# A change to a kernel

A Trainium2 kernel in raw Bass. Each change is traced through the code before it is run; then its result is given, and at the end why.

## The inputs

From the reference program:

~~~python
kernel_name = 'mk_conv_attn_hybrid_d2_conv_nchw128_r4_524494'
~~~

The reference program's inputs, by name, type and shape:

~~~text
x: float32 [8, 32, 16, 16]
L0_conv_w_off: float32 [18, 32, 3, 3]
L0_conv_b_off: float32 [18]
L0_conv_w_dcn: float32 [32, 32, 3, 3]
L1_attn_v_matrix: float32 [4, 8, 1, 32, 32]
L1_attn_q_matrix: float32 [4, 8, 1, 32, 32]
L1_ffn_gate_w: float32 [16, 32]
L1_ffn_gate_b: float32 [16]
L1_ffn_weight1: float32 [16, 33, 128]
L1_ffn_weight2: float32 [16, 129, 32]
~~~

## The kernel

This version passes the check below. Parts that the changes do not touch are left out, as marked.

~~~python
from contextlib import ExitStack
import numpy as np
import concourse.bass as bass
from concourse import mybir
F32 = mybir.dt.float32
ACT = mybir.ActivationFunctionType
ALU = mybir.AluOpType
AX = mybir.AxisListType
B, C, H, W = 8, 32, 16, 16
T = H * W
TAPS, KS = 9, 3
LAYERS, HEADS = 4, 8
E, HID, TOPK = 16, 128, 8
EPS = 1e-5
P = 128
GB = P // C
G = B // GB
PAIRS = GB // 2
BR = 4
BLOCKS = H // BR
BP = BR * W
UNITS = PAIRS * BLOCKS
WR = P // W
DENSE_ROWS = (0, WR)
LOCAL_ROWS = tuple(min(max(BR * j - 2, 0), H - WR) for j in range(BLOCKS))
NW = len(LOCAL_ROWS)
OC = 2 * TAPS
HATS = {"local": 4, "dense": 2}
RING = 3
def constants():
# ... lines 31 to 49 left out
    t["image_expert"] = np.tile(img[:, None] == np.arange(GB), (1, E))
# ... lines 51 to 56 left out
FIRST = ("identity", "pick_offsets")
def build(nc, ap):
# ... lines 59 to 61 left out
    with ExitStack() as ctx:
        def sb(name, shape):
            return ctx.enter_context(nc.sbuf_tensor(name, shape, F32))
        def sem(name):
            return ctx.enter_context(nc.semaphore(name))
        table = sb("table", [P, all_w])
        at = {}
        o = 0
        for n in list(FIRST) + [n for n in consts if n not in FIRST]:
            at[n] = table[:, o:o + consts[n].shape[1]]
            o += consts[n].shape[1]
        ident = at["identity"]
        same_image3 = at["same_image"].rearrange("p (b c) -> p b c", b=GB)
        x_in = [sb(f"x_in{g}", [P, T]) for g in range(G)]
        w_off = sb("w_off", [P, TAPS, GB * OC])
        b_off = sb("b_off", [P, 1])
        w_k47 = sb("w_k47", [P, 2, C])
        w_k8 = sb("w_k8", [P, P])
        q_t = sb("q_t", [P, LAYERS, HEADS * C])
        v_t = sb("v_t", [P, LAYERS, HEADS, C])
        v_d = sb("v_d", [P, LAYERS, HEADS, P])
        gate_w = sb("gate_w", [P, G, P])
        gate_b = sb("gate_b", [E, T])
# ... lines 85 to 100 left out
        is_near = ctx.enter_context(nc.sbuf_tensor("is_near", [1, 1], mybir.dt.int32))
        hat_y = sb("hat_y", [P, G, UNITS * TAPS * H])
        hat_x = sb("hat_x", [P, G, UNITS * TAPS * W])
        hats = sb("hats", [P, 2 * TAPS * T])
        wts = sb("wts", [P, 2, BLOCKS * TAPS * 2 * P])
        samp = sb("samp", [P, 2, 2, T])
        samp8 = sb("samp8", [P, T])
        x1 = [sb(f"x1_{g}", [P, T]) for g in range(G)]
        ln_sq = [sb(f"ln_sq{g}", [P, T]) for g in range(G)]
        ln_s = sb("ln_s", [P, 2, 7, G, 2 * GB])
        z_t = [[sb(f"z_t{n}_{g}", [P, 2, P]) for g in range(G)] for n in range(2)]
        z = [[sb(f"z{n}_{g}", [P, T]) for g in range(G)] for n in range(2)]
        gram = [sb(f"gram{g}", [P, P]) for g in range(G)]
        qg = [sb(f"qg{g}", [P, HEADS * C]) for g in range(G)]
        part = [sb(f"part{g}", [P, P]) for g in range(G)]
        step = [sb(f"step{g}", [P, P]) for g in range(G)]
        ga = [sb(f"ga{g}", [P, P]) for g in range(G)]
        x2 = [sb(f"x2_{g}", [P, T]) for g in range(G)]
        logit_r = sb("logit_r", [P, T])
        top = sb("top", [P, TOPK])
        neg_max = sb("neg_max", [P, 1])
        prob = sb("prob", [P, T])
        prob_s = sb("prob_s", [P, 2])
        chosen = sb("chosen", [P, T])
        route = sb("route", [P, T])
        route_t = sb("route_t", [P, 2, P])
        pool_d = sb("pool_d", [P, G, GB * E])
        pool_e = sb("pool_e", [P, E, B])
        hid = sb("hid", [P, P])
        ex_all = sb("ex_all", [P, 4, C])
        ex = sb("ex", [P, C])
        ex_d = sb("ex_d", [P, B, C])
        y = [sb(f"y{g}", [P, T]) for g in range(G)]
        bank = [ctx.enter_context(nc.psum_tensor(f"bank{i}", [P, 512], F32)) for i in range(8)]
        ring = bank[:RING]
        smp_ps = [bank[3], bank[4]]
        s8_ps = bank[5]
        conv_ps = bank[6]
        tok_ps = [bank[7], bank[6]]
        chain_ps = [bank[5], bank[4]]
        ch_ps = [bank[3], bank[2]]
        logit_ps = [bank[0], bank[1]]
        route_ps = [bank[1], bank[5]]
        pool_ps = [bank[4], bank[7]]
        warm_ps = bank[7]
        s = {n: sem(n) for n in (
            "x0_in", "x1_in", "tab0_in", "tab1_in", "woff_in", "wk_in", "qv_in", "ffn_in",
            "warm_set", "eps_set", "pad_set", "gn_var", "gn_std", "pad_done", "gn_done", "off_mm", "off_done", "gnt_mm",
            "gnt_done", "offt_mm", "offt_done", "dist_x", "abs_x", "hat_x", "dist_y", "abs_y", "hat_y", "near_n",
            "near_mm", "near_done", "vd_done", "prod", "tr_bank", "evac", "smp_mm", "smp0_done", "smp1_done",
            "s8_done", "conv_mm", "co_mm", "x1_done",
            "lg_mm", "top_done", "prob_done", "route_done", "rt_mm", "rt_done",
            "pl_mm", "pl_done", "sp_mm", "sp_done", "hid_mm", "hid_done", "ex_mm", "ex_done",
            "y_mm", "y_done", "out_done", "dve", "act")}
        for n in ("ln_mm", "ln_sq", "ln_var", "ln_std", "zt_done", "z_tr", "z_done", "gram_mm", "gram_done",
                  "qg_mm", "qg_done", "part_mm", "part_done", "step_mm", "step_done", "ga_mm", "ga_done",
                  "move_mm", "move_done", "next_mm", "att_mm", "x2_done"):
            s[n] = [sem(f"{n}{g}") for g in range(G)]
        block = ctx.enter_context(nc.Block())
        def windows(mode, j):
            return (j,) if mode == "local" else (0, NW - 1)
        def hats_of(mode, u):
            size = TAPS * P * len(windows(mode, 0))
            at_u = u % HATS[mode] * size
            return hats[:, at_u:at_u + size]
        def banks(mode, n, j):
            nw = len(windows(mode, 0))
            return n * TAPS * nw * BLOCKS // 4 + -(-TAPS * nw * (j + 1) // 4)
        PN = G * PAIRS
        U = PN * BLOCKS
        @block.sync
# ... lines 172 to 191 left out
        FFN_IN = 16 * 6
        PARTS = ((0, (0,)), (0, (1,)), (1, (0, 1)))
        def part_of(buf, k):
            g, pairs = PARTS[k]
            size = BLOCKS * TAPS * W
            return buf[:, g, pairs[0] * size:(pairs[-1] + 1) * size]
        def distance_x(eng, k):
            g, pairs = PARTS[k]
            n = len(pairs) * BLOCKS
            o = off_t[:, g, pairs[0] * BLOCKS * TAPS:(pairs[-1] + 1) * BLOCKS * TAPS, 1]
            eng.tensor_tensor(
                part_of(hat_x, k).rearrange("p (u n) -> p u n", u=n).rearrange("p u (k q) -> p u k q", k=TAPS),
                at["dx_base"].rearrange("p (k q) -> p k q", k=TAPS).unsqueeze(1).broadcast_to([P, n, TAPS, W]),
                o.rearrange("p (u k) -> p u k", k=TAPS).unsqueeze(3).broadcast_to([P, n, TAPS, W]),
                ALU.add).then_inc(s["dist_x"], 1)
        def distance_y(eng, k):
            g, pairs = PARTS[k]
            n = len(pairs)
            o = off_t[:, g, pairs[0] * BLOCKS * TAPS:(pairs[-1] + 1) * BLOCKS * TAPS, 0]
            eng.tensor_tensor(
                part_of(hat_y, k).rearrange("p (r n) -> p r n", r=n).rearrange("p r (u q) -> p r u q", q=H),
                at["dy_base"].rearrange("p (u q) -> p u q", q=H).unsqueeze(1).broadcast_to([P, n, BLOCKS * TAPS, H]),
                o.rearrange("p (r u) -> p r u", r=n).unsqueeze(3).broadcast_to([P, n, BLOCKS * TAPS, H]),
                ALU.add).then_inc(s["dist_y"], 1)
        @block.gpsimd
        def _(pool):
# ... lines 218 to 229 left out
            for l in range(LAYERS):
                pool.tensor_tensor(v_d[:, l].rearrange("p h (b c) -> p h b c", b=GB),
                                   v_t[:, l].unsqueeze(2).broadcast_to([P, HEADS, GB, C]),
                                   same_image3.unsqueeze(1).broadcast_to([P, HEADS, GB, C]),
                                   ALU.mult).then_inc(s["vd_done"], 1)
        @block.vector
        def _(dve):
            count = [0]
            def link(ins):
                count[0] += 1
                ins.then_inc(s["dve"], 1)
                dve.wait_ge(s["dve"], count[0])
            def newton(r, v, tmp, final, signal):
                link(dve.scalar_tensor_tensor(out=tmp, in0=r, scalar=-0.5, in1=r, op0=ALU.mult, op1=ALU.mult))
                link(dve.tensor_tensor(tmp, tmp, v, ALU.mult))
                ins = dve.scalar_tensor_tensor(out=final, in0=tmp, scalar=1.5, in1=r, op0=ALU.add, op1=ALU.mult)
                link(ins) if signal is None else ins.then_inc(signal, 1)
            def group_norm(g):
                dve.wait_ge(s["x0_in"] if g == 0 else s["x1_in"], 16)
                link(dve.bn_stats(gn_stats[:, g, :], x_in[g][:]))
                r = gn_r
# ... lines 251 to 257 left out
                dve.tensor_scalar(gn_pad[g][:, 1:H + 1, 1:W + 1], x_in[g][:].rearrange("p (h w) -> p h w", h=H),
                                  gn_mv[:, g, 0:1], r[:, g, 4:5], ALU.subtract, ALU.mult).then_inc(s["pad_done"], 1)
            def largest(g):
                dve.wait_ge(s["off_done"], g + 1)
                link(dve.tensor_reduce(near_max[:, g:g + 1], off[g][:], AX.X, ALU.max, apply_absolute_value=True))
            def count_near():
                dve.tensor_scalar(near_max[:], near_max[:], 1.0, 0.0, ALU.is_le, ALU.add,
                                  accum_out=near_n[:]).then_inc(s["near_n"], 1)
            def decide():
                dve.wait_ge(s["near_mm"], 1)
                dve.tensor_scalar(is_near[:], bank[6][0:1, 0:1], float(G * GB * TAPS), None,
                                  ALU.is_ge).then_inc(s["near_done"], 1)
            def hat(buf, k, absd, done):
                dve.wait_ge(s[absd], k + 1)
                d = part_of(buf, k)
                dve.tensor_scalar(d, d, 1.0, 1.0, ALU.min, ALU.subtract).then_inc(s[done], 1)
            def product(mode, u):
                nr, g, v = WR if mode == "local" else H, u // UNITS, u % UNITS
                if u in (0, BLOCKS, UNITS):
                    part = (0, BLOCKS, UNITS).index(u)
                    dve.wait_ge(s["hat_x"], part + 1)
                    dve.wait_ge(s["hat_y"], part + 1)
                old = u - HATS[mode]
                if old >= 0:
                    dve.wait_ge(s["tr_bank"], banks(mode, old // BLOCKS, old % BLOCKS))
                r0 = LOCAL_ROWS[v % BLOCKS] if mode == "local" else 0
                hy = hat_y[:, g, v * TAPS * H:(v + 1) * TAPS * H].rearrange("p (k q) -> p k q", k=TAPS)[:, :, r0:r0 + nr]
                hx = hat_x[:, g, v * TAPS * W:(v + 1) * TAPS * W].rearrange("p (k q) -> p k q", k=TAPS)
                out = hats_of(mode, u).rearrange("p (k m) -> p k m", k=TAPS).rearrange("p k (r q) -> p k r q", q=W)
                for taps in ((slice(0, 4), slice(4, TAPS)) if u == 0 else (slice(0, TAPS),)):
                    n = taps.stop - taps.start
                    dve.tensor_tensor(out[:, taps], hy[:, taps].unsqueeze(3).broadcast_to([P, n, nr, W]),
                                      hx[:, taps].unsqueeze(2).broadcast_to([P, n, nr, W]),
                                      ALU.mult).then_inc(s["prod"], 1)
            def sampled(n):
                dve.wait_ge(s["smp_mm"], n + 1)
                if n >= 1:
                    dve.wait_ge(s["conv_mm"], n)
                dve.tensor_copy(samp[:, 0].rearrange("p k t -> p (k t)"), smp_ps[0][:]).then_inc(s["smp0_done"], 1)
            def x1_sum(g):
                dve.wait_ge(s["co_mm"], g + 1)
                dve.tensor_tensor(x1[g][:], conv_ps[:, 0:T], x_in[g][:], ALU.add).then_inc(s["x1_done"], 1)
            def convolve(mode):
                for u in range(U):
                    product(mode, u)
                    n, j = divmod(u, BLOCKS)
                    if j == 2 and n >= 1:
                        sampled(n - 1)
                    if u == 2:
                        hat(hat_x, 1, "abs_x", "hat_x")
                    if u == 3:
                        hat(hat_y, 1, "abs_y", "hat_y")
                    if u == BLOCKS + 1:
                        hat(hat_x, 2, "abs_x", "hat_x")
                    if u == BLOCKS + 3:
                        hat(hat_y, 2, "abs_y", "hat_y")
                    if u == UNITS + 3:
                        x1_sum(0)
                    if u == UNITS + 6:
                        ln_variance(0, 0)
                    if u == UNITS + 7:
                        ln_scale(0, 0)
                gram_start(0)
                sampled(PN - 1)
                x1_sum(G - 1)
            seg = lambda a: a.rearrange("p (s c) -> p s c", c=C)
            def ln_variance(n, g):
                st = lambda k: ln_s[:, n, k, g, :]
                dve.wait_ge(s["ln_sq"][g], n + 1)
                dve.tensor_reduce(st(1), seg(ln_sq[g][:]), AX.X, ALU.add).then_inc(s["ln_var"][g], 1)
            def ln_scale(n, g):
                st = lambda k: ln_s[:, n, k, g, :]
                dve.wait_ge(s["ln_var"][g], n + 1)
                link(dve.tensor_scalar(st(2), st(1), 1.0 / C, EPS, ALU.mult, ALU.add))
                dve.wait_ge(s["ln_std"][g], n + 1)
                link(dve.reciprocal(st(4), st(3)))
                newton(st(4), st(2), st(5), st(6), None)
                dve.tensor_tensor(seg(z_t[n][g][:].rearrange("p h q -> p (h q)")), seg(tok_ps[g][:, 0:T]),
                                  st(6).unsqueeze(2).broadcast_to([P, 2 * GB, C]), ALU.mult).then_inc(s["zt_done"][g], 1)
            def gram_start(g):
                dve.wait_ge(s["gram_mm"][g], 1)
                dve.tensor_tensor(gram[g][:], tok_ps[g][:, 0:P], at["same_image"], ALU.mult).then_inc(s["gram_done"][g], 1)
            def chain_part(l, g):
                dve.wait_ge(s["part_mm"][g], l + 1)
                dve.scalar_tensor_tensor(out=part[g][:], in0=chain_ps[g][:, 0:P], scalar=1.0 / (T * HEADS),
                                         in1=at["first_identity"], op0=ALU.mult, op1=ALU.add).then_inc(s["part_done"][g], 1)
            def chain_step(l, g):
                dve.wait_ge(s["step_mm"][g], l + 1)
                dve.tensor_tensor(step[g][:], chain_ps[g][:, P:2 * P], at["same_image"],
                                  ALU.mult).then_inc(s["step_done"][g], 1)
            def chain_next(l, g):
                dve.wait_ge(s["next_mm"][g], l + 1)
                dve.tensor_copy(gram[g][:], chain_ps[g][:, 3 * P:4 * P]).then_inc(s["gram_done"][g], 1)
            def x2_sum(g):
                dve.wait_ge(s["att_mm"][g], 1)
                dve.tensor_tensor(x2[g][:], ch_ps[g][:, 0:T], x1[g][:], ALU.add).then_inc(s["x2_done"][g], 1)
            def experts():
                logit = logit_ps[0][:, 0:T]
                dve.wait_ge(s["lg_mm"], 1)
                dve.max(top[:], logit).then_inc(s["top_done"], 1)
                dve.wait_ge(s["top_done"], 1)
                dve.tensor_scalar(neg_max[:], top[:, 0:1], -1.0, None, ALU.mult).then_inc(s["top_done"], 1)
                link(dve.match_replace(logit_r[:], top[:], logit, -3.0e38))
                link(dve.tensor_tensor(chosen[:], logit, logit_r[:], ALU.not_equal))
                dve.wait_ge(s["prob_done"], 1)
                link(dve.reciprocal(prob_s[:, 1:2], prob_s[:, 0:1]))
                for h in range(2):
                    q = slice(h * P, (h + 1) * P)
                    dve.scalar_tensor_tensor(out=route[:, q], in0=prob[:, q], scalar=prob_s[:, 1:2], in1=chosen[:, q],
                                             op0=ALU.mult, op1=ALU.mult).then_inc(s["route_done"], 1)
                for g in range(G):
                    dve.wait_ge(s["pl_mm"], g + 1)
                    dve.tensor_tensor(pool_d[:, g], pool_ps[g][:, 0:GB * E], at["image_expert"],
                                      ALU.mult).then_inc(s["pl_done"], 1)
                dve.wait_ge(s["sp_mm"], 1)
                dve.tensor_tensor(pool_e[:].rearrange("p e (g b) -> p g e b", g=G),
                                  bank[5][:, 0:P].rearrange("p (g n) -> p g n", g=G)
                                  .rearrange("p g (e b) -> p g e b", e=E),
                                  at["quarter_expert"].unsqueeze(1).unsqueeze(3).broadcast_to([P, G, E, GB]),
                                  ALU.mult).then_inc(s["sp_done"], 1)
                dve.wait_ge(s["ex_mm"], 1)
                link(dve.tensor_tensor(ex_all[:], bank[7][:, 0:P].rearrange("p (e o) -> p e o", e=4),
                                       at["own_expert"].unsqueeze(2).broadcast_to([P, 4, C]), ALU.mult))
                link(dve.tensor_reduce(ex[:], ex_all[:].rearrange("p e o -> p o e"), AX.X, ALU.add))
                for g in range(G):
                    b = slice(g * GB, (g + 1) * GB)
                    dve.tensor_tensor(ex_d[:, b], ex[:].unsqueeze(1).broadcast_to([P, GB, C]),
                                      at["own_image"][:, b].unsqueeze(2).broadcast_to([P, GB, C]),
                                      ALU.mult).then_inc(s["ex_done"], 1)
                for g in range(G):
                    dve.wait_ge(s["y_mm"], g + 1)
# ... lines 389 to 398 left out
            hat(hat_x, 0, "abs_x", "hat_x")
            hat(hat_y, 0, "abs_y", "hat_y")
            largest(1)
            count_near()
            decide()
            dve.wait_ge(s["near_done"], 1)
            near_flag = dve.value_load(is_near[0:1, 0:1], min_val=0, max_val=1)
            links = count[0]
            with dve.If(near_flag):
                convolve("local")
            count[0] = links
            with dve.Else():
                convolve("dense")
            chain_part(0, 0)
            chain_step(0, 0)
            ln_variance(0, 1)
            ln_scale(0, 1)
            gram_start(1)
            chain_part(1, 0)
            for l in range(1, LAYERS):
                chain_step(l, 0)
                chain_part(l - 1, 1)
                if l == LAYERS - 1:
                    x2_sum(0)
                chain_step(l - 1, 1)
                chain_next(l - 1, 1)
                if l < LAYERS - 1:
                    chain_part(l + 1, 0)
            ln_variance(1, 0)
            ln_scale(1, 0)
            chain_part(LAYERS - 1, 1)
            chain_step(LAYERS - 1, 1)
            x2_sum(1)
            ln_variance(1, 1)
            ln_scale(1, 1)
            dve.wait_ge(s["ffn_in"], FFN_IN)
            experts()
        @block.scalar
        def _(act):
            act.dma_start(w_off[:], ap["w_off"]).then_inc(s["woff_in"], 16)
            act.wait_ge(s["eps_set"], 1)
            act.activation(prob[:, 0:1], eps[:, 0:1], ACT.Sqrt).then_inc(s["act"], 1)
            def group_norm(g):
                act.wait_ge(s["gn_var"], g + 1)
                act.activation(gn_r[:, g, 1:2], gn_mv[:, g, 1:2], ACT.Sqrt, bias=eps[:, 0:1]).then_inc(s["gn_std"], 1)
            def contiguous(g):
                act.wait_ge(s["pad_done"], g + 1)
                act.copy(gn[g][:].rearrange("p (h w) -> p h w", h=H),
                         gn_pad[g][:, 1:H + 1, 1:W + 1]).then_inc(s["gn_done"], 1)
            def offsets(g):
                act.wait_ge(s["off_mm"], g + 1)
                if g == 0:
                    act.wait_ge(s["woff_in"], 32)
                act.activation(off[g][:], bank[g][0:GB * OC, 0:T], ACT.Identity,
                               bias=b_off[0:GB * OC, 0:1]).then_inc(s["off_done"], 1)
            def windows_t(g):
                act.wait_ge(s["gnt_mm"], g + 1)
                act.copy(gn_t[g][:].rearrange("p w q -> p (w q)"), bank[2 + g][:]).then_inc(s["gnt_done"], 1)
            def magnitude(buf, k, dist, absd):
                act.wait_ge(s[dist], k + 1)
                d = part_of(buf, k)
                act.activation(d, d, ACT.Abs).then_inc(s[absd], 1)
            def sampled(n):
                act.wait_ge(s["smp_mm"], n + 1)
                if n >= 1:
                    act.wait_ge(s["conv_mm"], n)
                act.copy(samp[:, 1].rearrange("p k t -> p (k t)"), smp_ps[1][:]).then_inc(s["smp1_done"], 1)
                g, pr = divmod(n, PAIRS)
                if pr == PAIRS - 1:
                    if g:
                        act.wait_ge(s["co_mm"], g)
                    act.copy(samp8[:], s8_ps[:, 0:T]).then_inc(s["s8_done"], 1)
            def convolve(mode):
                nw = len(windows(mode, 0))
                per = TAPS * BLOCKS * nw // 4
                for n in range(PN):
                    if n >= 2:
                        act.wait_ge(s["smp_mm"], n - 1)
                    for i in range(per):
                        if n >= 1 and i == 2 * TAPS * nw // 4:
                            sampled(n - 1)
                        if n == PN - 1 and i == TAPS * nw // 4:
                            ln_square(0, 0)
                        if n == PN - 1 and i == 3 * TAPS * nw // 4:
                            ln_root(0, 0)
                        if n == 0 and i == 3 * TAPS * nw // 4:
                            magnitude(hat_x, 2, "dist_x", "abs_x")
                        if n == 1 and i == 2 * TAPS * nw // 4:
                            magnitude(hat_y, 2, "dist_y", "abs_y")
                        f = n * per + i
                        act.wait_ge(s["tr_bank"], f + 1)
                        act.copy(wts[:, n % 2, 512 * i:512 * i + 512], ring[f % RING][:]).then_inc(s["evac"], 1)
                sampled(PN - 1)
            def ln_square(n, g):
                act.wait_ge(s["ln_mm"][g], n + 1)
                act.activation(ln_sq[g][:], tok_ps[g][:, 0:T], ACT.Square).then_inc(s["ln_sq"][g], 1)
            def ln_root(n, g):
                act.wait_ge(s["ln_var"][g], n + 1)
                act.activation(ln_s[:, n, 3, g, :], ln_s[:, n, 1, g, :], ACT.Sqrt, bias=eps[:, 0:1],
                               scale=1.0 / C).then_inc(s["ln_std"][g], 1)
            def z_copy(n, g):
                act.wait_ge(s["z_tr"][g], n + 1)
                act.copy(z[n][g][:], (ch_ps, tok_ps)[n][g][:, 0:T]).then_inc(s["z_done"][g], 1)
            def chain_heads(l, g):
                act.wait_ge(s["qg_mm"][g], l + 1)
                act.copy(qg[g][:], tok_ps[g][:, 0:HEADS * C]).then_inc(s["qg_done"][g], 1)
            def chain_gram(l, g):
                act.wait_ge(s["ga_mm"][g], l + 1)
                act.copy(ga[g][:], chain_ps[g][:, 2 * P:3 * P]).then_inc(s["ga_done"][g], 1)
            def chain_next(l, g):
                act.wait_ge(s["next_mm"][g], l + 1)
                act.copy(gram[g][:], chain_ps[g][:, 3 * P:4 * P]).then_inc(s["gram_done"][g], 1)
            def chain_move(l, g):
                act.wait_ge(s["move_mm"][g], l + 1)
                act.copy(z[0][g][:], ch_ps[g][:, 0:T]).then_inc(s["move_done"][g], 1)
            for g in range(G):
                group_norm(g)
            for g in range(G):
                contiguous(g)
            offsets(0)
            magnitude(hat_x, 0, "dist_x", "abs_x")
            magnitude(hat_y, 0, "dist_y", "abs_y")
            offsets(1)
            windows_t(0)
            windows_t(1)
            magnitude(hat_x, 1, "dist_x", "abs_x")
            magnitude(hat_y, 1, "dist_y", "abs_y")
            act.wait_ge(s["offt_mm"], 2)
            act.copy(off_t[:, 1].rearrange("p u a -> p (u a)"), bank[5][:, 0:UNITS * OC]).then_inc(s["offt_done"], 1)
            act.wait_ge(s["near_done"], 1)
            near_flag = act.value_load(is_near[0:1, 0:1], min_val=0, max_val=1)
            with act.If(near_flag):
                convolve("local")
            with act.Else():
                convolve("dense")
            chain_heads(0, 0)
            z_copy(0, 0)
            ln_square(0, 1)
            chain_gram(0, 0)
            ln_root(0, 1)
            chain_next(0, 0)
            chain_move(0, 0)
            chain_heads(1, 0)
            z_copy(0, 1)
            for l in range(1, LAYERS):
                chain_heads(l - 1, 1)
                if l < LAYERS - 1:
                    chain_gram(l, 0)
                    chain_next(l, 0)
                chain_gram(l - 1, 1)
                if l < LAYERS - 1:
                    chain_move(l, 0)
                    chain_heads(l + 1, 0)
                    chain_move(l - 1, 1)
            ln_square(1, 0)
            ln_root(1, 0)
            chain_heads(LAYERS - 1, 1)
            chain_move(LAYERS - 2, 1)
            z_copy(1, 0)
            ln_square(1, 1)
            ln_root(1, 1)
            act.wait_ge(s["act"], 1)
            act.activation(prob[:, 0:1], eps[:, 0:1], ACT.Exp).then_inc(s["act"], 1)
            z_copy(1, 1)
            act.wait_ge(s["ffn_in"], FFN_IN)
            act.wait_ge(s["lg_mm"], 2)
            act.wait_ge(s["top_done"], 2)
            act.wait_ge(s["act"], 2)
            act.activation(prob[:], logit_ps[1][:, 0:T], ACT.Exp, bias=neg_max[:, 0:1],
                           accum_out=prob_s[:, 0:1]).then_inc(s["prob_done"], 1)
            for h in range(2):
                act.wait_ge(s["rt_mm"], h + 1)
                act.copy(route_t[:, h, :], route_ps[h][:, 0:P]).then_inc(s["rt_done"], 1)
            act.wait_ge(s["hid_mm"], 1)
            act.activation(hid[:], bank[6][:, 0:P], ACT.Gelu).then_inc(s["hid_done"], 1)
        @block.tensor
        def _(pe):
            def keep_busy(n):
                pe.wait_ge(s["warm_set"], 1)
                for _ in range(n):
                    pe.matmul(warm_ps[:, 0:T], warm[:, 0:P], warm[:], start=True, stop=True)
            def fill(n, out):
                for _ in range(n):
                    pe.matmul(out[:, 0:P // 2], warm[:, 0:P], warm[:, 0:P // 2], start=True, stop=True)
            def offsets(g, taps):
                pe.wait_ge(s["pad_done"], g + 1)
                if g == 0:
                    pe.wait_ge(s["woff_in"], 32)
                for t in taps:
                    dy, dx = divmod(t, KS)
                    mm = pe.matmul(bank[g][0:GB * OC, 0:T], w_off[:, t, :], gn_pad[g][:, dy:dy + H, dx:dx + W],
                                   start=(t == 0), stop=(t == TAPS - 1))
                if t == TAPS - 1:
                    mm.then_inc(s["off_mm"], 1)
            def windows_t(g):
                pe.wait_ge(s["gn_done"], g + 1)
                for w, r in enumerate(LOCAL_ROWS):
                    mm = pe.transpose(bank[2 + g][:, w * P:(w + 1) * P], gn[g][:, r * W:(r + WR) * W], ident)
                mm.then_inc(s["gnt_mm"], 1)
            def offsets_t(g):
                pe.wait_ge(s["off_done"], g + 1)
                if g == 0:
                    pe.wait_ge(s["tab0_in"], 16)
                out = bank[4 + g][:, 0:UNITS * OC].rearrange("p (r j c) -> p r j c", r=PAIRS, j=BLOCKS)
                pick = at["pick_offsets"][0:GB * OC].rearrange("p (r i c) -> p r i c", r=PAIRS, i=2)
                for j in range(BLOCKS):
                    for i in range(2):
                        mm = pe.matmul(out[i * BP:(i + 1) * BP, :, j, :], off[g][:, j * BP:(j + 1) * BP],
                                       pick[:, :, i, :], start=True, stop=True)
                mm.then_inc(s["offt_mm"], 1)
            def count_near():
                pe.wait_ge(s["tab1_in"], 16)
                pe.wait_ge(s["near_n"], 1)
                pe.matmul(bank[6][0:1, 0:1], near_n[:], at["row_channels"][0:GB * OC, :], start=True,
                          stop=True).then_inc(s["near_mm"], 1)
            def transposes(mode, u, half):
                n, j = divmod(u, BLOCKS)
                nw = len(windows(mode, 0))
                per = TAPS * BLOCKS * nw // 4
                pe.wait_ge(s["prod"], half + 1 if u == 0 else u + 2)
                for i in (range(4 * nw), range(4 * nw, TAPS * nw))[half]:
                    slot = j * TAPS * nw + i
# ... lines 621 to 650 left out
            def contract(n):
                g, pr = divmod(n, PAIRS)
                if n == 0:
                    pe.wait_ge(s["wk_in"], 32)
                if pr == 0 and g:
                    pe.wait_ge(s["x1_done"], g)
                pe.wait_ge(s["smp0_done"], n + 1)
                pe.wait_ge(s["smp1_done"], n + 1)
                for k in range(2):
                    for i in range(2):
                        b = 2 * pr + i
                        mm = pe.matmul(conv_ps[b * C:(b + 1) * C, 0:T], w_k47[:, k, :], samp[:, i, k, :],
                                       start=(k == 0), stop=False, tile_position=(0, b * C), skip_group_check=True)
                mm.then_inc(s["conv_mm"], 1)
                if pr == PAIRS - 1:
                    pe.wait_ge(s["s8_done"], g + 1)
                    pe.matmul(conv_ps[:, 0:T], w_k8[:], samp8[:], start=False, stop=True,
                              skip_group_check=True).then_inc(s["co_mm"], 1)
            def convolve(mode):
                pe.wait_ge(s["gnt_done"], G)
                for u in range(U):
                    transposes(mode, u, 0)
                    transposes(mode, u, 1)
                    if u > BLOCKS and u % BLOCKS == 2:
                        contract(u // BLOCKS - 1)
                    if u >= 2:
                        sample(mode, u - 2, 0)
                        sample(mode, u - 2, 1)
                    if u == UNITS + 3:
                        center(0, 0)
                for u in range(U - 2, U):
                    for i in range(2):
                        sample(mode, u, i)
                    if u == U - 2:
                        gram_start(0)
                pe.wait_ge(s["qv_in"], 32)
                chain_heads(0, 0)
                contract(PN - 1)
            def center(n, g):
                src = (x1, x2)[n]
                if n == 0:
                    pe.wait_ge(s["x1_done"], g + 1)
                else:
                    pe.wait_ge(s["x2_done"][g], 1)
                for h in range(2):
                    mm = pe.matmul(tok_ps[g][:, h * P:(h + 1) * P], src[g][:, h * P:(h + 1) * P], at["center"],
                                   start=True, stop=True)
                mm.then_inc(s["ln_mm"][g], 1)
            def gram_start(g):
                pe.wait_ge(s["zt_done"][g], 1)
                for h in range(2):
                    mm = pe.matmul(tok_ps[g][:, 0:P], z_t[0][g][:, h, :], z_t[0][g][:, h, :], start=(h == 0), stop=(h == 1))
                mm.then_inc(s["gram_mm"][g], 1)
            def z_back(n, g):
                pe.wait_ge(s["zt_done"][g], n + 1)
                for h in range(2):
                    mm = pe.transpose((ch_ps, tok_ps)[n][g][:, h * P:(h + 1) * P], z_t[n][g][:, h, :], ident)
                mm.then_inc(s["z_tr"][g], 1)
            def chain_heads(l, g):
                pe.wait_ge(s["gram_done"][g], l + 1)
                pe.matmul(tok_ps[g][:, 0:HEADS * C], gram[g][:], q_t[:, l, :], start=True, stop=True).then_inc(s["qg_mm"][g], 1)
            def chain_part(l, g):
                pe.wait_ge(s["qg_done"][g], l + 1)
                pe.wait_ge(s["vd_done"], l + 1)
                for k in range(HEADS // 4):
                    for r in range(4):
                        h = 4 * k + r
                        mm = pe.matmul(chain_ps[g][r * C:(r + 1) * C, 0:P], qg[g][:, h * C:(h + 1) * C], v_d[:, l, h, :],
                                       start=(k == 0), stop=(k == HEADS // 4 - 1), tile_position=(0, r * C),
                                       skip_group_check=True)
                mm.then_inc(s["part_mm"][g], 1)
            def chain_step(l, g):
                pe.wait_ge(s["part_done"][g], l + 1)
                pe.matmul(chain_ps[g][:, P:2 * P], at["spread"], part[g][:], start=True, stop=True).then_inc(s["step_mm"][g], 1)
            def chain_gram(l, g):
                pe.wait_ge(s["step_done"][g], l + 1)
                pe.matmul(chain_ps[g][:, 2 * P:3 * P], gram[g][:], step[g][:], start=True,
                          stop=True).then_inc(s["ga_mm"][g], 1)
            def chain_move(l, g, half):
                if l:
                    pe.wait_ge(s["move_done"][g], l)
                else:
                    pe.wait_ge(s["z_done"][g], 1)
                q = slice(half * P, (half + 1) * P)
                mm = pe.matmul(ch_ps[g][:, q], step[g][:], z[0][g][:, q], start=True, stop=True)
                if half == 1:
                    mm.then_inc(s["move_mm"][g], 1)
            def chain_next(l, g):
                pe.wait_ge(s["ga_done"][g], l + 1)
                pe.matmul(chain_ps[g][:, 3 * P:4 * P], step[g][:], ga[g][:], start=True, stop=True).then_inc(s["next_mm"][g], 1)
            def attend(g):
                pe.wait_ge(s["step_done"][g], LAYERS)
                pe.wait_ge(s["move_done"][g], LAYERS - 1)
                pe.matmul(ch_ps[g][:, 0:T], step[g][:], z[0][g][:], start=True, stop=True).then_inc(s["att_mm"][g], 1)
            def gate_start():
                pe.wait_ge(s["ffn_in"], FFN_IN)
                pe.wait_ge(s["z_done"][0], 2)
                for m in range(2):
                    pe.matmul(logit_ps[m][:, 0:T], at["expert_columns"][0:E, :], gate_b[:], start=True, stop=False)
                    pe.matmul(logit_ps[m][:, 0:T], gate_w[:, 0, :], z[1][0][:], start=False, stop=False)
            def experts():
                pe.wait_ge(s["z_done"][1], 2)
                for m in range(2):
                    pe.matmul(logit_ps[m][:, 0:T], gate_w[:, 1, :], z[1][1][:], start=False,
                              stop=True).then_inc(s["lg_mm"], 1)
                fill(8, bank[3])
                for h in range(2):
                    pe.wait_ge(s["route_done"], h + 1)
                    pe.transpose(route_ps[h][:, 0:P], route[:, h * P:(h + 1) * P], ident).then_inc(s["rt_mm"], 1)
                pe.matmul(bank[6][:, 0:P], b1[:], at["expert_columns"][0:E, :], start=True, stop=False,
                          skip_group_check=True)
                fill(2, bank[0])
                for h in range(2):
                    pe.wait_ge(s["rt_done"], h + 1)
                    for g in range(G):
# ... lines 766 to 768 left out
                        if h == 1:
                            mm.then_inc(s["pl_mm"], 1)
                fill(2, bank[0])
                pe.wait_ge(s["pl_done"], G)
                pe.matmul(bank[5][:, 0:P], at["spread"], pool_d[:].rearrange("p g q -> p (g q)"), start=True,
                          stop=True).then_inc(s["sp_mm"], 1)
                fill(3, bank[0])
                pe.wait_ge(s["sp_done"], 1)
                for j in range(E // 4):
                    mm = pe.matmul(bank[6][:, 4 * B * j:4 * B * (j + 1)], w1[:, j, :],
                                   pool_e[:, 4 * j:4 * j + 4, :].rearrange("p e i -> p (e i)"), start=False,
                                   stop=(j == E // 4 - 1), skip_group_check=True)
                mm.then_inc(s["hid_mm"], 1)
                pe.matmul(bank[7][:, 0:P], at["expert_columns"][0:E, :], b2[:].rearrange("e j o -> e (j o)"),
                          start=True, stop=False, skip_group_check=True)
                pe.wait_ge(s["hid_done"], 1)
                for q in range(4):
                    mm = pe.matmul(bank[7][q * 4 * B:(q + 1) * 4 * B, 0:P], hid[:, q * 4 * B:(q + 1) * 4 * B],
                                   w2[:, 4 * q:4 * q + 4, :].rearrange("p e o -> p (e o)"), start=False, stop=True,
                                   tile_position=(0, q * 4 * B), skip_group_check=True)
                mm.then_inc(s["ex_mm"], 1)
                fill(4, bank[0])
                for g in range(G):
                    pe.wait_ge(s["ex_done"], g + 1)
                    pe.wait_ge(s["x2_done"][g], 1)
                    pe.matmul(ch_ps[g][:, 0:T], ex_d[:, g * GB:(g + 1) * GB, :].rearrange("p b o -> p (b o)"), route[:],
                              start=True, stop=True).then_inc(s["y_mm"], 1)
            keep_busy(5)
            offsets(0, range(TAPS))
# ... lines 798 to 805 left out
            pe.wait_ge(s["near_done"], 1)
            near_flag = pe.value_load(is_near[0:1, 0:1], min_val=0, max_val=1)
            with pe.If(near_flag):
                convolve("local")
            with pe.Else():
                convolve("dense")
            z_back(0, 0)
            chain_part(0, 0)
            center(0, 1)
            chain_step(0, 0)
            chain_gram(0, 0)
            chain_move(0, 0, 0)
            chain_next(0, 0)
            chain_move(0, 0, 1)
            chain_heads(1, 0)
            fill(2, bank[1])
            gram_start(1)
            chain_part(1, 0)
            z_back(0, 1)
            for l in range(1, LAYERS):
                chain_heads(l - 1, 1)
                chain_step(l, 0)
                chain_part(l - 1, 1)
                if l < LAYERS - 1:
                    chain_gram(l, 0)
                    chain_move(l, 0, 0)
                else:
                    attend(0)
                chain_step(l - 1, 1)
                if l < LAYERS - 1:
                    chain_next(l, 0)
                    chain_move(l, 0, 1)
                chain_gram(l - 1, 1)
                if l < LAYERS - 1:
                    chain_heads(l + 1, 0)
                else:
                    center(1, 0)
                chain_next(l - 1, 1)
                if l < LAYERS - 1:
                    chain_move(l - 1, 1, 0)
                    chain_part(l + 1, 0)
                    chain_move(l - 1, 1, 1)
            chain_heads(LAYERS - 1, 1)
            chain_move(LAYERS - 2, 1, 0)
            chain_move(LAYERS - 2, 1, 1)
            chain_part(LAYERS - 1, 1)
            z_back(1, 0)
            chain_step(LAYERS - 1, 1)
            fill(2, bank[1])
            attend(1)
            center(1, 1)
            gate_start()
            fill(1, bank[3])
            z_back(1, 1)
            experts()
def kernel(x, L0_conv_w_off, L0_conv_b_off, L0_conv_w_dcn, L1_attn_v_matrix, L1_attn_q_matrix,
           L1_ffn_gate_w, L1_ffn_gate_b, L1_ffn_weight1, L1_ffn_weight2):
    import concourse.bacc as bacc
    from concourse.bass_utils import run_bass_kernel_spmd
    f = np.float32
    consts = constants()
    names = list(FIRST) + [n for n in consts if n not in FIRST]
    a = {"table": np.concatenate([consts[n] for n in names], axis=1)}
    a["x"] = np.asarray(x).reshape(G, P, T)
# ... lines 870 to 875 left out
    a["b_off"][:GB * OC, 0] = np.tile(np.asarray(L0_conv_b_off), GB)
# ... lines 877 to 881 left out
    a["w_k8"] = w8.reshape(P, P)
    q = np.asarray(L1_attn_q_matrix)[:, :, 0].transpose(3, 0, 1, 2).reshape(C, LAYERS, HEADS * C)
    a["q_t"] = np.tile(q, (GB, 1, 1))
    v = np.asarray(L1_attn_v_matrix)[:, :, 0].transpose(3, 0, 1, 2)
    a["v_t"] = np.tile(v, (GB, 1, 1, 1))
# ... lines 887 to 898 left out
    ap = {n: nc.dram_tensor("in_" + n, v.shape, F32, kind="ExternalInput").ap() for n, v in a.items()}
    ap["out"] = nc.dram_tensor("out", (G, P, T), F32, kind="ExternalOutput").ap()
# ... lines 901 to 904 left out
~~~

## The check

Each version is built for the chip and then run in the instruction-level simulator with its race detector on. The run must end, and the outputs must be finite and agree with the reference within bounds. A version can fail by a data race, a semaphore race, a deadlock, NaN or inf, wrong values, a read of memory that it has not written, or a refusal by the build. The simulator fills memory that was never written with NaN and refuses most reads of bytes that still belong to an earlier tile. The race detector takes semaphore waits and drains, with what follows from them, as order. Queue order serves between TensorE's matmuls and transposes, except in the row-tile case below; on another engine it does not order a compute instruction's write after an earlier compute instruction's read, whatever the distance. It also counts as data races, when nothing orders them, two engines on one PSUM bank and 32-partition quadrant, reads included; two matmuls from different row tiles of one tiling mode into one bank and quadrant; and two Pool instructions in which different Q7 cores both read or both write the same 16 partitions, the cores being counted from each operand's start partition. A wait on an engine's compute instruction covers its earlier compute instructions. Most reads of SBUF or PSUM bytes last written under another tensor's name are refused, padding included.

## Change 1, to the kernel above

~~~diff
--- before.py
+++ after.py
@@ -115,6 +115,7 @@
         part = [sb(f"part{g}", [P, P]) for g in range(G)]
         step = [sb(f"step{g}", [P, P]) for g in range(G)]
         ga = [sb(f"ga{g}", [P, P]) for g in range(G)]
+        gram_r = [sb(f"gram_r{g}", [P, P]) for g in range(G)]
         x2 = [sb(f"x2_{g}", [P, T]) for g in range(G)]
         logit_r = sb("logit_r", [P, T])
         top = sb("top", [P, TOPK])
@@ -142,6 +143,7 @@
         logit_ps = [bank[0], bank[1]]
         route_ps = [bank[1], bank[5]]
         pool_ps = [bank[4], bank[7]]
+        rep_ps = [bank[0], bank[1]]
         warm_ps = bank[7]
         s = {n: sem(n) for n in (
             "x0_in", "x1_in", "tab0_in", "tab1_in", "woff_in", "wk_in", "qv_in", "ffn_in",
@@ -153,7 +155,7 @@
             "pl_mm", "pl_done", "sp_mm", "sp_done", "hid_mm", "hid_done", "ex_mm", "ex_done",
             "y_mm", "y_done", "out_done", "dve", "act")}
         for n in ("ln_mm", "ln_sq", "ln_var", "ln_std", "zt_done", "z_tr", "z_done", "gram_mm", "gram_done",
-                  "qg_mm", "qg_done", "part_mm", "part_done", "step_mm", "step_done", "ga_mm", "ga_done",
+                  "qg_mm", "qg_done", "part_mm", "part_done", "rep_mm", "rep_done", "step_mm", "step_done", "ga_mm", "ga_done",
                   "move_mm", "move_done", "next_mm", "att_mm", "x2_done"):
             s[n] = [sem(f"{n}{g}") for g in range(G)]
         block = ctx.enter_context(nc.Block())
@@ -345,6 +347,10 @@
                 dve.wait_ge(s["step_mm"][g], l + 1)
                 dve.tensor_tensor(step[g][:], chain_ps[g][:, P:2 * P], at["same_image"],
                                   ALU.mult).then_inc(s["step_done"][g], 1)
+            def chain_gram(l, g):
+                dve.wait_ge(s["ga_mm"][g], l + 1)
+                dve.tensor_tensor(ga[g][:], chain_ps[g][:, 2 * P:3 * P], at["same_image"],
+                                  ALU.mult).then_inc(s["ga_done"][g], 1)
             def chain_next(l, g):
                 dve.wait_ge(s["next_mm"][g], l + 1)
                 dve.tensor_copy(gram[g][:], chain_ps[g][:, 3 * P:4 * P]).then_inc(s["gram_done"][g], 1)
@@ -411,16 +417,20 @@
                 convolve("dense")
             chain_part(0, 0)
             chain_step(0, 0)
+            chain_gram(0, 0)
             ln_variance(0, 1)
             ln_scale(0, 1)
             gram_start(1)
             chain_part(1, 0)
             for l in range(1, LAYERS):
                 chain_step(l, 0)
+                if l < LAYERS - 1:
+                    chain_gram(l, 0)
                 chain_part(l - 1, 1)
                 if l == LAYERS - 1:
                     x2_sum(0)
                 chain_step(l - 1, 1)
+                chain_gram(l - 1, 1)
                 chain_next(l - 1, 1)
                 if l < LAYERS - 1:
                     chain_part(l + 1, 0)
@@ -502,9 +512,9 @@
             def chain_heads(l, g):
                 act.wait_ge(s["qg_mm"][g], l + 1)
                 act.copy(qg[g][:], tok_ps[g][:, 0:HEADS * C]).then_inc(s["qg_done"][g], 1)
-            def chain_gram(l, g):
-                act.wait_ge(s["ga_mm"][g], l + 1)
-                act.copy(ga[g][:], chain_ps[g][:, 2 * P:3 * P]).then_inc(s["ga_done"][g], 1)
+            def chain_repeat(l, g):
+                act.wait_ge(s["rep_mm"][g], l + 1)
+                act.copy(gram_r[g][:], rep_ps[g][:, 0:P]).then_inc(s["rep_done"][g], 1)
             def chain_next(l, g):
                 act.wait_ge(s["next_mm"][g], l + 1)
                 act.copy(gram[g][:], chain_ps[g][:, 3 * P:4 * P]).then_inc(s["gram_done"][g], 1)
@@ -532,24 +542,27 @@
             with act.Else():
                 convolve("dense")
             chain_heads(0, 0)
+            chain_repeat(0, 0)
             z_copy(0, 0)
             ln_square(0, 1)
-            chain_gram(0, 0)
             ln_root(0, 1)
             chain_next(0, 0)
             chain_move(0, 0)
             chain_heads(1, 0)
+            chain_repeat(1, 0)
             z_copy(0, 1)
             for l in range(1, LAYERS):
                 chain_heads(l - 1, 1)
+                chain_repeat(l - 1, 1)
                 if l < LAYERS - 1:
-                    chain_gram(l, 0)
                     chain_next(l, 0)
-                chain_gram(l - 1, 1)
+                if l >= 2:
+                    chain_move(l - 2, 1)
                 if l < LAYERS - 1:
                     chain_move(l, 0)
                     chain_heads(l + 1, 0)
-                    chain_move(l - 1, 1)
+                if l + 1 < LAYERS - 1:
+                    chain_repeat(l + 1, 0)
             ln_square(1, 0)
             ln_root(1, 0)
             chain_heads(LAYERS - 1, 1)
@@ -685,6 +698,7 @@
                         gram_start(0)
                 pe.wait_ge(s["qv_in"], 32)
                 chain_heads(0, 0)
+                chain_repeat(0, 0)
                 contract(PN - 1)
             def center(n, g):
                 src = (x1, x2)[n]
@@ -722,11 +736,14 @@
             def chain_step(l, g):
                 pe.wait_ge(s["part_done"][g], l + 1)
                 pe.matmul(chain_ps[g][:, P:2 * P], at["spread"], part[g][:], start=True, stop=True).then_inc(s["step_mm"][g], 1)
+            def chain_repeat(l, g):
+                pe.matmul(rep_ps[g][:, 0:P], at["spread"], gram[g][:], start=True, stop=True).then_inc(s["rep_mm"][g], 1)
             def chain_gram(l, g):
-                pe.wait_ge(s["step_done"][g], l + 1)
-                pe.matmul(chain_ps[g][:, 2 * P:3 * P], gram[g][:], step[g][:], start=True,
+                pe.wait_ge(s["rep_done"][g], l + 1)
+                pe.matmul(chain_ps[g][:, 2 * P:3 * P], gram_r[g][:], part[g][:], start=True,
                           stop=True).then_inc(s["ga_mm"][g], 1)
             def chain_move(l, g, half):
+                pe.wait_ge(s["step_done"][g], l + 1)
                 if l:
                     pe.wait_ge(s["move_done"][g], l)
                 else:
@@ -736,6 +753,7 @@
                 if half == 1:
                     mm.then_inc(s["move_mm"][g], 1)
             def chain_next(l, g):
+                pe.wait_ge(s["step_done"][g], l + 1)
                 pe.wait_ge(s["ga_done"][g], l + 1)
                 pe.matmul(chain_ps[g][:, 3 * P:4 * P], step[g][:], ga[g][:], start=True, stop=True).then_inc(s["next_mm"][g], 1)
             def attend(g):
@@ -818,40 +836,46 @@
             chain_next(0, 0)
             chain_move(0, 0, 1)
             chain_heads(1, 0)
-            fill(2, bank[1])
+            chain_repeat(1, 0)
+            fill(1, bank[1])
             gram_start(1)
             chain_part(1, 0)
             z_back(0, 1)
             for l in range(1, LAYERS):
                 chain_heads(l - 1, 1)
+                chain_repeat(l - 1, 1)
                 chain_step(l, 0)
+                if l < LAYERS - 1:
+                    chain_gram(l, 0)
+                if l >= 2:
+                    chain_move(l - 2, 1, 0)
                 chain_part(l - 1, 1)
                 if l < LAYERS - 1:
-                    chain_gram(l, 0)
+                    chain_next(l, 0)
                     chain_move(l, 0, 0)
                 else:
                     attend(0)
+                if l >= 2:
+                    chain_move(l - 2, 1, 1)
                 chain_step(l - 1, 1)
-                if l < LAYERS - 1:
-                    chain_next(l, 0)
-                    chain_move(l, 0, 1)
                 chain_gram(l - 1, 1)
                 if l < LAYERS - 1:
+                    chain_move(l, 0, 1)
                     chain_heads(l + 1, 0)
-                else:
+                if l + 1 < LAYERS - 1:
+                    chain_repeat(l + 1, 0)
+                if l == LAYERS - 1:
                     center(1, 0)
                 chain_next(l - 1, 1)
                 if l < LAYERS - 1:
-                    chain_move(l - 1, 1, 0)
                     chain_part(l + 1, 0)
-                    chain_move(l - 1, 1, 1)
             chain_heads(LAYERS - 1, 1)
             chain_move(LAYERS - 2, 1, 0)
             chain_move(LAYERS - 2, 1, 1)
             chain_part(LAYERS - 1, 1)
             z_back(1, 0)
             chain_step(LAYERS - 1, 1)
-            fill(2, bank[1])
+            fill(2, bank[0])
             attend(1)
             center(1, 1)
             gate_start()
~~~

### Trace

1. Hunks in order.
- New SBUF `gram_r[g]`, [128,128] fp32.
- `rep_ps = [bank[0], bank[1]]`; both banks are also `ring` slots and `logit_ps`.
- New semaphores `rep_mm[g]`, `rep_done[g]`.
- DVE gains `chain_gram`: reads `chain_ps[g][:, 2P:3P]`, masks with `same_image`, writes `ga[g]`.
- DVE order: `chain_gram` follows each `chain_step` with l < 3.
- ACT loses `chain_gram`, gains `chain_repeat` (`rep_ps[g]` to `gram_r[g]`); `chain_move(·,1)` moves later.
- PE `convolve` gains `chain_repeat(0, 0)`.
- PE `chain_repeat` has no wait; PE `chain_gram` waits `rep_done` in place of `step_done` and reads `gram_r`, `part`; `chain_move` and `chain_next` gain `step_done` waits.
- PE order rewritten; `fill(1, bank[1])`; late `fill(2, bank[1])` moved to `bank[0]`.

2. The removed wait. `chain_ps = [bank[5], bank[4]]`, so for g = 0 the columns 0:128 (part), 128:256 (step), 256:384 (ga) and 384:512 (next) all lie in bank 5, on all 128 partitions. In the passing code PE `chain_gram` began with `pe.wait_ge(s["step_done"][g], l + 1)`. That wait held the write to `chain_ps[g][:, 2 * P:3 * P]` until DVE `chain_step` had finished reading `chain_ps[g][:, P:2 * P]`. The new function waits only `pe.wait_ge(s["rep_done"][g], l + 1)`. Does anything else separate the PE write from the DVE read?

3. First trip, l = 0, g = 0, by hand.
- PE `chain_step(0, 0)`: waits `part_done[0] >= 1`, writes bank 5 columns 128:256, raises `step_mm[0]` to 1.
- DVE `chain_step(0, 0)`: waits `step_mm[0] >= 1`, reads bank 5 columns 128:256, raises `step_done[0]` to 1 on completion.
- PE `chain_gram(0, 0)`, the next PE call: waits `rep_done[0] >= 1`, writes bank 5 columns 256:384.
- `rep_done[0]` comes from ACT `chain_repeat(0, 0)`. ACT's earlier waits are `qg_mm[0] >= 1`, `rep_mm[0] >= 1`, those in `convolve` and those before it. All refer to instructions issued before PE `chain_step(0, 0)`, so none can carry `step_done[0]`.
- The first PE wait on `step_done[0]` is in `chain_move(0, 0, 0)`, after `chain_gram(0, 0)`.
- In the other direction, DVE's read waits only `step_mm[0] >= 1`; `ga_mm[0]` is awaited in DVE `chain_gram(0, 0)`, after the read.

The DVE read of columns 128:256 and the PE write of columns 256:384 are unordered both ways. The Trainium skill, page "PSUM — Partial Sum Buffer", states that two engines on the same bank and quadrant collide even at different addresses, and the check counts this as a data race. Both accesses cover all four quadrants of bank 5. This is a bank conflict.

4. Middle and last trips. In the loop at l = 1, PE issues `chain_step(1, 0)` and directly `chain_gram(1, 0)`, waiting `rep_done[0] >= 2`. ACT `chain_repeat(1, 0)` depends on `rep_mm[0] >= 2`, raised before PE `chain_step(1, 0)`. DVE `chain_step(1, 0)` is again unordered with the write. For g = 1, PE `chain_step(l - 1, 1)` is directly followed by `chain_gram(l - 1, 1)` on bank 4, for l = 1, 2, 3, with the same gap. At l = 3, g = 0 no `chain_gram` is issued. The conflict occurs six times in all.

5. Could something earlier come first? PE `chain_repeat(0, 0)` writes bank 0, a `ring` slot that ACT evacuates. In local mode per = 9·4·1/4 = 9 and PN = 4, so f runs 0..35; bank 0 is last read at f = 33. In dense mode per = 18, f runs to 71, last bank 0 read at f = 69. PE `chain_repeat(0, 0)` follows the `sample` calls of the last unit. Whether `sample` waits on `evac` for those copies lies in lines that are left out, so this is not settled here. If it were open it would also be a data race.

6. Operand of `chain_repeat`. It reads `gram[g]` with no wait of its own, but each call follows `chain_heads(l, g)` with the same l, which waits `gram_done[g] >= l + 1`: (0,0) in `convolve`, (1,0) before the loop, (l-1,1) at the loop head, (2,0) at l = 1. The read is ordered after its writer. The matmul is [128,128] by [128,128] from SBUF into PSUM, legal. `gram_r[g]` is written by ACT before `rep_done`, which PE `chain_gram` awaits, so no unwritten bytes are read.

7. `fill(1, bank[1])` against `rep_ps[1]`. The fill is a PE write ahead of PE `chain_repeat(0, 1)` in queue order, and ACT reads `rep_ps[1]` only after `rep_mm[1] >= 1`. Closed. The late `fill(2, bank[0])` follows PE `chain_gram(2, 0)`, which waited `rep_done[0] >= 3`, the last ACT read of `rep_ps[0]`. `gate_start` writes banks 0 and 1 after `rep_done[1] >= 3` was awaited in `chain_gram(2, 1)`. Reuse of `rep_ps[0]` by `chain_repeat(1, 0)` follows `chain_gram(0, 0)` with `rep_done[0] >= 1`. These are covered.

8. Deadlock up to the first conflict? PE `convolve` ends with `chain_heads(0, 0)`, `chain_repeat(0, 0)`, `contract(3)`. `contract(3)` needs `smp0_done`, `smp1_done` >= 4 and `s8_done` >= 2, raised inside DVE and ACT `convolve`. ACT then runs `chain_heads(0, 0)`, `chain_repeat(0, 0)`, `z_copy(0, 0)`, fed by PE in that order. PE `z_back(0, 0)`, `chain_part(0, 0)`, `center(0, 1)`, `chain_step(0, 0)` need `zt_done[0]`, `qg_done[0]` and `vd_done`, `x1_done >= 2`, `part_done[0]`, all reachable. PE reaches `chain_gram(0, 0)` without a cycle.

9. Later order, l = 1. PE `chain_next(0, 0)` needs `ga_done[0] >= 1` from DVE `chain_gram(0, 0)`, which precedes `ln_variance(0, 1)`: no cycle. In the loop PE `chain_part(0, 1)` needs ACT `chain_heads(0, 1)`; PE `chain_next(1, 0)` needs DVE `chain_gram(1, 0)`, issued before DVE `chain_part(0, 1)`; ACT `chain_next(1, 0)` follows `chain_repeat(0, 1)`. At l = 2, ACT `chain_move(0, 1)` waits `move_mm[1] >= 1` from PE `chain_move(0, 1, 1)`, which follows `chain_move(2, 0, 0)`; that one needs `move_done[0] >= 2` from ACT `chain_move(1, 0)` of the earlier trip. No cycle on these trips. Counts: `move_mm[1]` reaches 3, `rep_mm[g]` reaches 3 for each g, matching the waits.

10. Values. `ga` becomes mask(gram_rᵀ·part) with gram_r = spreadᵀ·gram, that is gramᵀ·spread·part masked, against gramᵀ·mask(spreadᵀ·part) before. Equality depends on `spread` in `constants`, which is left out. The build is not strained: 1 KiB more per partition and four semaphores; the DVE op has one PSUM input.

11. Weighing. The dropped `step_done` wait in PE `chain_gram` leaves a PE write and a DVE read on bank 5, same quadrants, with no order on any schedule, first at l = 0, g = 0. No printed line closes it, and no deadlock or unwritten read precedes it. The ring reuse in step 5 is only possible and of the same kind. The run is expected to stop on a PSUM bank data race.

Verdict before the run: it fails with a data race (chance of passing: 3 in 100).

### Result

The version failed with a data race.

~~~text
PsumBankConflict: PSUM bank conflict (core 0): DVE READ(bank5) and the earlier PE WRITE(bank5) both use PSUM bank 5, partitions 0-31, and nothing orders them: the earlier instruction is PE instruction #391 and engine DVE is only synchronized with PE instructions through #390.
Prior Instruction I-2171 :  PE Matmult wait:S[rep_done0]>=1 out=[dt.float32@bank5_set+256:[[512, 128], [1, 128]]] in=[dt.float32@part0_set:[[128, 128], [1, 128]], dt.float32@gram_r0_set:[[128, 128], [1, 128]]] start_tensor_calc=True stop_tensor_calc=True tile_size=(128, 128) tile_position=(0, 0)  update:S[ga_mm0]++1
Current Instruction I-316 : DVE TensorTensor wait:S[step_mm0]>=1 out=[dt.float32@step0_set:[[128, 128], [1, 128]]] in=[dt.float32@bank5_set+128:[[512, 128], [1, 128]], dt.float32@table_set+200:[[1653, 128], [1, 128]]] op=AluOpType.mult  update:S[step_done0]++1
~~~

## Trying a fix

Steps 2 to 4 found this: the PE Matmult I-2171, waiting only `rep_done0`, writes `bank5` at 256 while DVE I-316 reads it at 128. A repair must separate them; moving `ga` into `rep_ps[g]` does so for both g and keeps the product independent of `step_done`.

~~~diff
--- before.py
+++ after.py
@@ -350,5 +350,5 @@
             def chain_gram(l, g):
                 dve.wait_ge(s["ga_mm"][g], l + 1)
-                dve.tensor_tensor(ga[g][:], chain_ps[g][:, 2 * P:3 * P], at["same_image"],
+                dve.tensor_tensor(ga[g][:], rep_ps[g][:, P:2 * P], at["same_image"],
                                   ALU.mult).then_inc(s["ga_done"][g], 1)
             def chain_next(l, g):
@@ -741,5 +741,5 @@
             def chain_gram(l, g):
                 pe.wait_ge(s["rep_done"][g], l + 1)
-                pe.matmul(chain_ps[g][:, 2 * P:3 * P], gram_r[g][:], part[g][:], start=True,
+                pe.matmul(rep_ps[g][:, P:2 * P], gram_r[g][:], part[g][:], start=True,
                           stop=True).then_inc(s["ga_mm"][g], 1)
             def chain_move(l, g, half):
~~~

The product now leaves banks 5 and 4. In banks 0 and 1 it follows the ACT read through `rep_done`, and `chain_next` waits `ga_done` before the next `chain_repeat`, the late fill or `gate_start` writes there. The wait order is unchanged, so no new cycle arises. The left-out `sample` likely orders the ring copies before `chain_repeat(0, 0)`, and the left-out `spread` likely makes the values equal. Those two points are the remaining risk. Chance of passing: 90 in 100.

The patched version passed the check.

The run confirms that the two redirected column references pass the check; the patched version was not run on a chip. The patch cures the fault for both values of g and adds no wait. The product still does not wait for the masked `step`, so no part of the change is given up. The forecast guessed at the left-out `sample` and `spread` and marked both as likely; the run reports no race or wrong values there.

## Why change 1 failed

The Trainium skill, page "PSUM — Partial Sum Buffer", gives the rule that decides: two engines may not be on one bank and quadrant at once, even at disjoint columns. Before the change, `pe.wait_ge(s["step_done"][g], l + 1)` in PE `chain_gram` kept the write behind the DVE read. On a chip (not run), an overlap in time would raise `PSUM_COLLISION`, status 1004, and mostly give the reader wrong data.

The trace in hindsight. Steps 2 and 3 decided it: they named the dropped `step_done` wait and the pair of accesses, and both hold. Steps 5 and 10 rested on left-out lines (`sample`, `constants`) and left their doubts open. The patched version keeps `chain_repeat(0, 0)` writing `rep_ps[0]` at the same place and keeps the same product for `ga`, so the ring reuse raises no race in the check and the values agree within bounds. It also keeps the new order of calls, which ends without deadlock, in line with steps 8 and 9.

To carry over. When the semaphore wait in front of a PSUM access is replaced or removed, check whether the old wait also kept that access apart from another engine's read or write in the same PSUM bank and quadrant, at whatever columns.
